# A change to a kernel

A Trainium2 kernel in raw Bass. Each change is traced through the code before it is run; then its result is given, and at the end why.

## The inputs

The reference program's inputs, by name, type and shape:

~~~text
x: float32 [8, 256, 256]
ctx_1024: float32 [8, 256, 256]
L0_attn_Wqkv: float32 [256, 768]
L0_attn_bqkv: float32 [768]
L0_attn_Wout: float32 [256, 256]
L0_attn_bout: float32 [256]
L0_xattn_Wq: float32 [256, 256]
L0_xattn_bq: float32 [256]
L0_xattn_Wk: float32 [256, 256]
L0_xattn_bk: float32 [256]
L0_xattn_Wv: float32 [256, 256]
L0_xattn_bv: float32 [256]
L0_xattn_Wo: float32 [256, 256]
L0_xattn_bo: float32 [256]
L0_ffn_W1: float32 [1024, 256]
L0_ffn_b1: float32 [1024]
L0_ffn_W2: float32 [256, 1024]
L0_ffn_b2: float32 [256]
L1_attn_W_write: float32 [256, 256]
L1_attn_W_read: float32 [256, 256]
L1_attn_decay: float32 [4]
L1_attn_log_alpha: float32 [4]
L1_xattn_W_qa: float32 [8, 256, 256]
L1_xattn_b_qa: float32 [8, 256]
L1_xattn_W_ka: float32 [8, 256, 256]
L1_xattn_b_ka: float32 [8, 256]
L1_xattn_W_va: float32 [8, 256, 256]
L1_xattn_b_va: float32 [8, 256]
L1_xattn_W_qt: float32 [8, 256, 256]
L1_xattn_b_qt: float32 [8, 256]
L1_xattn_W_kt: float32 [8, 256, 256]
L1_xattn_b_kt: float32 [8, 256]
L1_xattn_W_vt: float32 [8, 256, 256]
L1_xattn_b_vt: float32 [8, 256]
L1_xattn_W_o: float32 [8, 256, 256]
L1_xattn_b_o: float32 [8, 256]
L1_xattn_W_ffn: float32 [8, 256, 256]
L1_xattn_b_ffn: float32 [8, 256]
L1_xattn_gamma: float32 [8, 256]
L1_xattn_beta: float32 [8, 256]
L1_xattn_gating_factor: float32 [8]
L1_ffn_Wg: float32 [256, 8]
L1_ffn_bg: float32 [8]
L1_ffn_W1: float32 [8, 256, 1024]
L1_ffn_W2: float32 [8, 1024, 256]
L1_ffn_W3: float32 [8, 256, 1024]
~~~

## The kernel

This version passes the check below. Parts that the changes do not touch are left out, as marked.

~~~python
import numpy as np
import concourse.bass as bass
from concourse import mybir
from concourse.alu_op_type import AluOpType as ALU
from collections import namedtuple
from contextlib import ExitStack
F32 = mybir.dt.float32
BF16 = mybir.dt.bfloat16
I32 = mybir.dt.int32
U32 = mybir.dt.uint32
ACT = mybir.ActivationFunctionType
AX = mybir.AxisListType
# ... lines 13 to 15 left out
D = 256
NT = T // P
# ... lines 18 to 47 left out
TOPK = 2
SLOTS = 256
SHIFTS = (7, 8)
TILES = 24
TABLE = TILES
PIECES_OF_TILE = 6
ST = SLOTS // P
PAIR_TILES, SINGLE_TILES = 15, 9
SIZES = [1 if i % 2 == 0 and i // 2 < SINGLE_TILES - 1 or i == TILES - 1 else ST for i in range(TILES)]
assert TILES == PAIR_TILES + SINGLE_TILES and SIZES.count(1) == SINGLE_TILES and PAIR_TILES * ST + SINGLE_TILES >= TOK * TOPK // P + E - 1
COLUMN = [PAIR_TILES + SIZES[:i].count(1) if SIZES[i] == 1 else SIZES[:i].count(ST) for i in range(TILES)]
# ... lines 59 to 144 left out
    0x3 1x2 0x2 1x2 0x4 1x14 0x2 1x6 0x1 1x2 0x4 1x1 0x6 1x1 0x1 1x7 0x1 1x1 0x5 1x1 0x5 1x1 0x2 1x4 0x1 1x2 0x2 1x6 0x1
    1x1 0x4 1x4 0x2 1x3 0x1 1x1 0x1 1x2 0x2 1x1 0x2 1x1 0x1 1x1 0x12 1x3 0x1 1x1 0x1 1x12 0x10 1x1 0x3 1x10 0x1 1x1 0x1
    1x3 4x1 1x1 4x1 0x1 4x1 0x2 1x1 0x3 4x2 1x1 4x1 0x1 1x1 0x1 1x1 0x1 1x1 0x8 1x1 0x6 1x1 0x21 1x1 0x3 1x1 0x9 1x1 0x5
    1x8 0x3 1x18 0x7 1x2 0x20 1x1 0x2 1x9 0x7 1x12 0x3 1x32 0x1 1x7 0x1 1x2 0x2 1x3 0x2 1x1 0x2 1x1 0x2 1x2 0x1 1x2 0x3
    1x2 0x2 1x2 0x2 1x1 0x11 1x3 0x3 1x2 0x2 1x2 0x4 1x14 0x2 1x6 0x1 1x2 0x1 1x1 0x7 1x1 0x2 1x2 0x1 1x6 0x1 1x1 0x5 1x1
    0x7 1x4 0x1 1x2 0x2 1x6 0x1 1x1 0x4 1x4 0x2 1x3 0x1 1x1 0x1 1x2 0x2 1x1 0x2 1x1 0x1 1x1 0x12 1x3 0x1 1x1 0x1 1x12 0x10
    1x1 0x3 1x10 0x1 1x1 0x1 1x3 4x1 1x1 4x1 0x1 4x1 0x2 1x1 0x3 4x2 1x1 4x1 0x1 1x1 0x1 1x1 0x1 1x1 0x8 1x1 0x5 1x1 0x22
    1x1 0x3 1x1 0x9 1x1 0x5 1x8 0x2 1x18 0x28 1x2 0x2 1x10 0x7 1x12 0x3 1x32 0x1 1x7 0x1 1x2 0x2 1x3 0x2 1x1 0x2 1x1 0x2
    1x2 0x1 1x2 0x3 1x2 0x2 1x2 0x2 1x1 0x11 1x3 0x3 1x2 0x2 1x2 0x4 1x14 0x2 1x6 0x1 1x2 0x4 1x1 0x6 1x1 0x1 1x7 0x1 1x1
    0x5 1x1 0x5 1x1 0x2 1x4 0x1 1x2 0x2 1x6 0x1 1x1 0x4 1x4 0x2 1x3 0x1 1x1 0x1 1x2 0x2 1x1 0x2 1x1 0x1 1x1 0x12 1x3 0x1
    1x1 0x1 1x12 0x10 1x1 0x3 1x10 0x1 1x1 0x1 1x3 4x1 1x1 4x1 1x1 4x4 2x1 3x1""",
    "dve": """0x7 1x3 0x2 1x2 0x3 3x2 0x4 1x1 0x5 1x1 0x8 3x1 0x2 3x1 1x17 3x1 1x1 3x1 1x1 3x1 1x5 0x1 3x3 0x2 3x1 0x5 3x1 0x1 3x5
    1x1 0x4 1x2 3x1 1x5 3x1 1x4 3x1 0x1 1x2 0x5 1x4 3x1 0x5 1x1 0x41 1x8 0x2 1x2 0x1 1x8 0x1 1x2 0x1 1x26 0x1 1x3 0x1 1x1
    0x3 1x1 0x7 1x1 0x5 1x1 0x5 1x20 0x6 1x3 0x2 1x1 0x2 1x1 0x1 1x1 0x1 1x3 0x1 1x1 0x1 1x1 0x2 1x1 0x1 1x1 0x1 1x1 0x1
    1x3 0x2 1x2 0x2 1x2 0x4 1x1 0x2 1x1 0x5 1x2 0x6 1x2 0x5 1x2 0x2 1x2 0x1 1x3 0x2 1x4 0x5 1x1 0x5 1x21 0x1 1x1 0x4 1x1
    0x3 1x2 0x1 1x1 4x3 0x1 4x1 0x3 4x2 1x1 0x5 1x1 0x4 1x1 0x5 1x1 0x8 4x2 0x2 4x2 1x1 4x1 1x2 4x1 1x10 0x1 1x5 0x6 1x2
    0x1 1x1 0x1 1x1 0x3 1x1 0x7 1x5 0x19 1x1 0x1 1x16 0x22 1x1 0x4 1x9 0x2 1x2 0x1 1x8 0x1 1x2 0x1 1x26 0x1 1x3 0x1 1x1
    0x3 1x1 0x7 1x1 0x10 1x21 0x6 1x3 0x2 1x1 0x2 1x1 0x1 1x1 0x1 1x3 0x1 1x1 0x1 1x1 0x2 1x1 0x1 1x1 0x1 1x1 0x1 1x3 0x1
    1x2 0x2 1x1 0x4 1x1 0x2 1x1 0x5 1x2 0x6 1x2 0x5 1x2 0x2 1x2 0x1 1x3 0x2 1x4 0x5 1x1 0x5 1x21 0x1 1x1 0x4 1x1 0x3 1x2
    0x1 1x1 4x3 0x1 4x2 0x3 4x2 1x1 0x5 1x1 0x4 1x1 0x5 1x1 0x8 4x3 0x2 4x2 1x1 4x1 1x2 4x1 1x10 0x1 1x5 0x7 1x2 0x1 1x1
    0x2 1x1 0x7 1x1 0x1 1x5 0x19 1x1 0x1 1x16 0x5 1x1 0x21 1x9 0x2 1x2 0x1 1x8 0x1 1x2 0x1 1x26 0x1 1x3 0x1 1x1 0x3 1x1
    0x7 1x1 0x10 1x21 0x6 1x3 0x2 1x1 0x2 1x1 0x1 1x1 0x1 1x4 0x1 1x1 0x1 1x1 0x2 1x1 0x2 1x2 0x1 1x2 0x1 1x2 0x2 1x1 0x4
    1x1 0x2 1x1 0x5 1x2 0x6 1x2 0x5 1x2 0x2 1x2 0x1 1x3 0x2 1x4 0x5 1x1 0x5 1x21 0x1 1x1 0x4 1x1 0x3 1x2 0x1 1x1 4x3 0x1
    4x2 0x3 4x2 1x1 0x5 1x1 0x4 1x1 0x5 1x1 0x8 4x3 0x2 4x2 1x1 4x1 1x2 4x1 1x10 0x1 1x5 0x6 1x2 0x1 1x1 0x1 1x1 0x3 1x1
    0x7 1x5 0x19 1x1 0x1 1x16 0x22 1x1 0x4 1x9 0x2 1x2 0x1 1x8 0x1 1x2 0x1 1x26 0x1 1x3 0x1 1x1 0x3 1x1 0x7 1x1 0x10 1x21
    0x6 1x3 0x2 1x1 0x2 1x1 0x1 1x1 0x1 1x3 0x1 1x1 0x1 1x1 0x2 1x1 0x1 1x1 0x1 1x1 0x1 1x3 0x1 1x2 0x2 1x1 0x4 1x1 0x2
    1x1 0x5 1x2 0x6 1x2 0x5 1x2 0x2 1x2 0x1 1x3 0x2 1x4 0x5 1x1 0x5 1x21 0x1 1x1 0x4 1x1 0x3 1x2 0x1 1x1 4x3 1x1 4x2 1x1
    4x1 1x1 4x1 1x1 4x7 2x1""",
    "act": """0x6 3x2 0x1 1x4 0x5 3x1 1x3 0x6 1x5 0x8 1x5 0x2 1x1 0x1 1x7 0x2 1x1 0x1 1x6 0x3 1x2 0x12 1x13 0x4 1x4 0x14 1x1 0x2 1x5
    0x1 1x11 0x2 1x2 0x10 1x8 0x1 1x2 0x2 1x2 0x4 1x1 0x8 1x1 0x1 1x12 0x11 1x6 0x5 1x5 0x5 1x10 0x1 4x2 1x1 4x3 0x10 4x4
    0x1 1x2 0x5 1x3 0x8 1x5 0x9 1x4 0x2 1x2 0x1 1x8 0x2 1x6 0x7 1x15 0x4 1x4 0x14 1x1 0x2 1x5 0x1 1x11 0x2 1x2 0x10 1x8
    0x1 1x2 0x2 1x2 0x3 1x1 0x8 1x1 0x1 1x11 0x11 1x6 0x5 1x5 0x5 1x10 0x1 4x1 1x1 4x4 0x10 4x4 0x1 4x1 1x2 0x5 1x3 0x8
    1x5 0x9 1x4 0x2 1x2 0x1 1x8 0x3 1x6 0x6 1x15 0x4 1x4 0x14 1x1 0x2 1x5 0x1 1x11 0x2 1x2 0x9 1x1 0x1 1x9 0x3 1x2 0x3 1x1
    0x8 1x1 0x1 1x11 0x11 1x6 0x5 1x5 0x5 1x10 0x1 4x1 1x1 4x4 0x10 4x5 0x1 1x2 0x5 1x3 0x8 1x5 0x9 1x4 0x2 1x2 0x1 1x8
    0x2 1x6 0x7 1x15 0x4 1x4 0x14 1x1 0x2 1x5 0x1 1x11 0x2 1x2 0x10 1x8 0x1 1x2 0x2 1x2 0x3 1x1 0x8 1x1 0x1 1x11 0x11 1x6
    0x5 1x5 0x5 1x10 0x1 4x1 1x1 4x9 2x1""",
    "pool": """1x2 0x4 1x2 4x3 0x3 1x3 0x2 1x2 0x2 1x2 0x5 1x1 0x1 1x5 0x3 1x1 4x4 1x2 0x2 4x1 1x2 4x2 0x3 1x3 0x2 1x2 0x2 1x2 0x5
    1x1 0x1 1x5 0x3 1x1 4x3 1x2 0x2 4x1 1x2 4x2 0x3 1x3 0x2 1x2 0x2 1x2 0x5 1x1 0x1 1x5 0x3 1x1 4x3 1x2 0x2 4x1 1x2 4x2
    0x3 1x3 0x2 1x2 0x2 1x2 0x5 1x1 0x1 1x5 0x2 1x2 4x4 2x1 3x1""",
    "sp": """3x16 0x3 1x3 0x2 1x2 0x2 1x2 0x2 1x2 0x2 1x2 0x2 1x2 0x1 1x1 2x1""",
}
NORMS = 6
PER_BATCH = {"input_turned": 16, "input": 16, "context": 16, "stored": 16, "res": 5, "variance": NORMS, "rstd": NORMS, "normed": NORMS,
             "n_landmarks": 1, "n_half": 4, "n_neg": 1, "n_shift": 2 * PINV_ITERS, "n_zeros": 1, "n_exp2": 1, "n_a": 1, "n_answers": 1,
             "n_ones": 1,
# ... lines 190 to 196 stand in the diff
def words(kind, shape):
    n = int(np.prod(shape))
    n = n if kind == F32 else (n + 1) // 2
    return n + n % 2
def words_before(table, name):
    names = list(table)
    return words_of({n: table[n] for n in names[:names.index(name)]})
def words_of(table):
    return sum(words(kind, shape) for kind, *shape in table.values())
def carve(arena, sizes):
    at, out = 0, {}
    for name, (kind, *shape) in sizes.items():
        n = int(np.prod(shape))
        w = words(kind, shape)
        v = arena[:, at:at + w]
        if kind == BF16:
            v = v.bitcast(BF16)
        v = v[:, 0:n]
        if len(shape) == 2:
            v = v.rearrange("p (a b) -> p a b", a=shape[0])
        if len(shape) == 3:
            v = v.rearrange("p (a b c) -> p a b c", a=shape[0], b=shape[1])
        if len(shape) == 4:
            v = v.rearrange("p (a b c d) -> p a b c d", a=shape[0], b=shape[1], c=shape[2])
        out[name] = v
        at += w
    return out, at
NYSTROM = {
    "q": (F32, NC, T), "k": (F32, NC, T), "qb": (BF16, NC, T), "kb": (BF16, NC, T),
    "v": (F32, NT, H0, VW), "qs": (F32, NC, M), "ks": (F32, NC, M), "kl": (F32, NC, M),
    "qlm": (F32, NC, 2, M), "klm": (F32, NC, 2, M), "qlmb": (BF16, NC, 2, M), "klmb": (BF16, NC, 2, M),
    "mx1": (F32, GROUPS32, NT * 4), "mx3": (F32, GROUPS32, NC), "mx2": (F32, PAIRS), "sum2": (F32, PAIRS), "rs2": (F32, PAIRS),
    "neg": (BF16, 3, P), "negT": (BF16, 3, P), "ry": (F32, PAIRS),
    "a": (F32, PAIRS, M), "az": (F32, PAIRS, M + DH0), "aT": (F32, PAIRS, M), "jz": (F32, PAIRS, M + DH0),
    "jt": (F32, PAIRS, M), "wt": (F32, PAIRS, M), "g": (F32, PAIRS, ROWS32),
    "e1": (F32, GROUPS32, NC, T), "e3": (F32, GROUPS32, NT, NC * P),
}
HIGH, LOW = 0, 1
HALVES = (slice(0, M), slice(M, P))
TERMS = ((HIGH, HIGH), (HIGH, LOW), (LOW, HIGH))
SQUARE, WIDE = (F32, PAIRS, M), (F32, PAIRS, M + DH0)
PINV = {"q": {"qw": WIDE, "st": SQUARE}}
CS = [3.25 ** i for i in range(PINV_ITERS + 1)]
DILATED = {
    "qm": (F32, 2, NC, T), "k": (F32, NC, T), "qmb": (BF16, 2, NC, T), "kb": (BF16, NC, T),
# ... lines 242 to 262 left out
ROUTED = {
    "lg": (F32, NT, E), "top": (F32, NT, E), "topi": (U32, NT, E), "topf": (F32, NT, TOPK),
    "gap": (F32, NT), "exp": (F32, NT), "sum": (F32, NT), "wts": (F32, TOPK, NT), "hit": (F32, TOPK, NT, E), "selb": (BF16, NT, E),
    "rank": (F32, NT, E), "posf": (F32, TOPK, NT), "posi": (U32, TOPK, NT),
# ... lines 267 to 273 left out
ROWS = ("v0", "o0", "dv", "do", "ff2", "va", "vt", "go", "gf")
# ... lines 275 to 337 left out
def layers_programs(nc, a, shared, kept):
    ctx = ExitStack()
    with ctx:
# ... lines 341 to 345 left out
        def sem(name):
            if name not in sems:
                sems[name] = kept.enter_context(nc.semaphore(name))
            return sems[name]
        def side_by_side(name, widths, kind=F32, rows=1, room=None):
            total = sum(widths.values())
            whole = sb(name, [P, rows, total], kind) if room is None else room[:, None, 0:total]
            at, views = 0, {}
            for n, w in widths.items():
                views[n] = whole[:, :, at:at + w] if rows > 1 else whole[:, 0, at:at + w]
                at += w
            return whole, views
        slot_rows = sb_kept("slot_rows", [P, STREAMS, TOPK, NT, WIDE_ROW])
# ... lines 359 to 362 left out
        for group, names in GROUPS.items():
            whole_W[group], views = side_by_side("w_" + group, {n: MATRICES[n] for n in names}, rows=NC)
# ... lines 365 to 367 left out
        whole_rows, rows = side_by_side("rows", {n: D for n in ROWS})
# ... lines 369 to 393 left out
        psum = [ctx.enter_context(nc.psum_tensor(f"bank{i}", [P, 512], F32)) for i in range(8)]
        for s in range(STREAMS):
# ... lines 396 to 401 left out
            v["m"]["rows"] = slot_rows[:, s]
# ... lines 403 to 434 left out
        def act_setup(act):
            yield
            act.wait_ge(loaded["tables"], LOADED_TABLES)
            act.activation(small[:, 0:4], bias["decay"][:], ACT.Exp, scale=-1.0).then_inc(set_up_act, 1)
# ... lines 439 to 442 left out
            act.activation(small[:, 12:13], bias["gate"][:], ACT.Exp, scale=-1.0).then_inc(set_up_act, 1)
            for h in range(H1):
                act.activation(dec0[:, h, :], exponents, ACT.Exp, bias=bias["alpha"][:, h:h + 1],
                               scale=small[:, 8 + h:9 + h])
                act.activation(dec1[:, h, :], exponents[:, 0:P], ACT.Exp, bias=bias["alpha"][:, h:h + 1],
                               scale=small[:, 8 + h:9 + h]).then_inc(set_up_act, 1)
# ... lines 449 to 514 left out
        def pe_tokens(pe, bat, name, w, col, x, chunks=NC):
# ... lines 516 to 681 left out
        def dve_nystrom(dve, bat, link):
# ... lines 683 to 709 left out
            dve.tensor_tensor(n["v"][:, :, :, 0:DH0], b[:].rearrange("p (t h d) -> p t h d", t=NT, h=H0),
                              rows["v0"].rearrange("p (h d) -> p h d", h=H0)[:, None].to_broadcast([P, NT, H0, DH0]),
# ... lines 712 to 821 left out
        def act_nystrom(act, bat):
# ... lines 823 to 829 left out
            for m in range(NC):
                last = act.activation(n["k"][:, m, :], b[:, m * T:(m + 1) * T], ACT.Identity, bias=bias["k0"][:, m:m + 1])
# ... lines 832 to 834 left out
            act.copy(n["qb"][:], n["q"][:]).then_inc(sem(f"n_half{s}"), 1)
# ... lines 836 to 838 left out
            act.copy(n["kb"][:], n["k"][:]).then_inc(sem(f"n_half{s}"), 1)
            yield
            act.wait_ge(sem(f"n_landmarks{s}"), due("n_landmarks", bat, 1))
            act.copy(n["klmb"][:], n["klm"][:]).then_inc(sem(f"n_half{s}"), 1)
            act.copy(n["qlmb"][:], n["qlm"][:]).then_inc(sem(f"n_half{s}"), 1)
# ... lines 844 to 850 left out
            act.copy(n["negT"][:].rearrange("p a b -> p (a b)"), b[:, 0:3 * P // 2].bitcast(BF16))\
# ... lines 852 to 863 left out
            for g in range(2):
                yield
                b = bk.await_filled(act, f"n_aT_{g}")
                act.copy(n["aT"][:, 4 * g:4 * g + 4], b[:, 0:4 * M].rearrange("p (a m) -> p a m", m=M))\
                    .then_inc(bk.emptied(f"n_aT_{g}"), 1)
            yield
            for g in range(2):
                yield
                b = bk.await_filled(act, f"n_kz_{g}")
                act.copy(n["jz"][:, 4 * g:4 * g + 4], b[:, 0:4 * (M + DH0)].rearrange("p (a m) -> p a m", m=M + DH0))\
                    .then_inc(bk.emptied(f"n_kz_{g}"), 1)
            for i in range(PINV_ITERS):
# ... lines 876 to 878 left out
                for g in range(2):
                    yield
                    b = bk.await_filled(act, f"n_qw{i}_{g}")
                    act.copy(n["qw"][:, 4 * g:4 * g + 4, cols], b[:, 0:4 * width].rearrange("p (a m) -> p a m", m=width))\
# ... lines 883 to 885 left out
        def pool_nystrom(pool, bat):
# ... lines 887 to 897 left out
            if bat >= STREAMS:
                yield
                pool.wait_ge(sem(f"m_logits{s}"), due("m_logits", bat, 0))
            pool.tensor_tensor(out=v["res"][:], in0=v["x"][:], in1=rows["o0"][:, None, :].to_broadcast([P, NT, D]),
# ... lines 902 to 939 left out
        def act_norm(act, bat, name):
            s, v, bk = bat % STREAMS, st[bat], st[bat]["bk"]
            b = bk.await_filled(act, name)
            act.copy(x_of(bat), b[:].rearrange("p (c t) -> p c t", c=NC)).then_inc(bk.emptied(name), 1)
# ... lines 944 to 1076 left out
        def dve_dilated(dve, bat, link):
# ... lines 1078 to 1089 left out
            for u in range(2):
                own = n["v"][:, 0].rearrange("p t (e u w) -> p t e u w", u=2, w=ROWS32)[:, :, :, u, u * DH0:(u + 1) * DH0]
                last = dve.tensor_tensor(own, b[:].rearrange("p (t e u d) -> p t e u d", t=NT, u=2, d=DH0)[:, :, :, u],
                                         rows["dv"].rearrange("p (e u d) -> p e u d", u=2, d=DH0)[:, None, :, u]
# ... lines 1094 to 1159 left out
        def act_dilated(act, bat):
# ... lines 1161 to 1164 left out
            for m in range(NC):
                last = act.activation(n["k"][:, m, :], b[:, m * T:(m + 1) * T], ACT.Identity, bias=bias["dk"][:, m:m + 1])
# ... lines 1167 to 1169 left out
            act.copy(n["qmb"][:], n["qm"][:]).then_inc(sem(f"d_high{s}"), 1)
            yield
            bk.await_emptied(act, "d_k")
            act.copy(n["kb"][:], n["k"][:]).then_inc(sem(f"d_high{s}"), 1)
            yield
            b = bk.await_filled(act, "d_negT")
            act.copy(n["negT"][:].rearrange("p a b -> p (a b)"), b[:, 0:P].bitcast(BF16)).then_inc(bk.emptied("d_negT"), 1)
# ... lines 1177 to 1188 left out
            act.copy(n["coef"][:, 0:NC * T], b[:]).then_inc(bk.emptied("d_coef0"), 1)
            yield
            b = bk.await_filled(act, "d_coef12")
            act.copy(n["coef"][:, NC * T:], b[:, 0:NC * (P + M)]).then_inc(bk.emptied("d_coef12"), 1)
            yield
            b = bk.await_filled(act, "d_xT")
            act.copy(v["f"]["xb"][:, HIGH].rearrange("p c t -> p (c t)"), b[:]).then_inc(sem(f"f_half{s}"), 1)
        def pool_dilated(pool, bat):
# ... lines 1197 to 1200 left out
            pool.tensor_tensor(out=v["res"][:], in0=v["x"][:], in1=rows["do"][:, None, :].to_broadcast([P, NT, D]),
# ... lines 1202 to 1246 left out
        def act_ffn(act, bat):
# ... lines 1248 to 1250 left out
            for i in range(FC // 2):
# ... lines 1252 to 1259 left out
                act.copy(n["hb"][:, HIGH, 2 * i:2 * i + 2, :], n["h"][:, 2 * i:2 * i + 2, :]).then_inc(sem(f"f_high{s}"), 1)
# ... lines 1261 to 1277 left out
        def pool_ffn(pool, bat):
# ... lines 1279 to 1281 left out
            pool.tensor_tensor(out=v["res"][:], in0=v["x"][:], in1=rows["ff2"][:, None, :].to_broadcast([P, NT, D]),
# ... lines 1283 to 1321 left out
        def act_memory(act, bat):
# ... lines 1323 to 1326 left out
            act.copy(n["v"][:].rearrange("p t d -> p (t d)"), b[:]).then_inc(bk.emptied("r_v"), 1)
            yield
            b = bk.await_filled(act, "r_r")
            act.copy(n["r"][:].rearrange("p c t -> p (c t)"), b[:]).then_inc(bk.emptied("r_r"), 1)
# ... lines 1331 to 1440 left out
        def dve_gated(dve, bat, link):
# ... lines 1442 to 1454 left out
            for i, k in enumerate(("va", "vt")):
                yield
                b = bk.await_filled(dve, "g_" + k)
                dve.tensor_tensor(n["v"][:, 2 * i:2 * i + 2, :], b[:].rearrange("p (t d) -> p t d", t=NT),
                                  rows[k][:, None, :].to_broadcast([P, NT, D]), ALU.add).then_inc(bk.emptied("g_" + k), 1)
# ... lines 1460 to 1492 left out
            dve.tensor_tensor(n["f"][:], b[:].rearrange("p (t d) -> p t d", t=NT),
                              rows["gf"][:, None, :].to_broadcast([P, NT, D]), ALU.add).then_inc(bk.emptied("g_ffn"), 1)
# ... lines 1495 to 1499 left out
        def act_gated(act, bat):
# ... lines 1501 to 1503 left out
            def high(i):
                act.wait_ge(sem(f"g_sum{s}"), due("g_sum", bat, i + 1))
                act.copy(n["hb"][:, i], n["sum"][:, i].rearrange("p c t -> p (c t)"))\
                    .then_inc(sem(f"g_high{s}"), 1)
            for i, (key, _, scale) in enumerate(ROPES):
# ... lines 1509 to 1516 left out
                for m in range(NC):
                    last = act.activation(n["feat"][:, i % 2, m, :], b[:, m * T:(m + 1) * T], ACT.Identity,
                                          bias=bias[key][:, m:m + 1], scale=scale)
# ... lines 1520 to 1527 left out
            act.copy(n["negT"][:].rearrange("p a b -> p (a b)"), b[:, 0:P].bitcast(BF16)).then_inc(bk.emptied("g_negT"), 1)
# ... lines 1529 to 1538 left out
            for c in range(NC):
                last = act.activation(n["nT"][:, c, :], b[:, c * T:(c + 1) * T], ACT.Identity,
                                      bias=bias["beta"][:, c:c + 1], scale=bias["gamma"][:, c:c + 1])
            last.then_inc(bk.emptied("g_nT"), 1)
        def pool_gated(pool, bat):
# ... lines 1544 to 1547 left out
            pool.tensor_tensor(out=v["res"][:], in0=v["x"][:], in1=rows["go"][:, None, :].to_broadcast([P, NT, D]),
# ... lines 1549 to 1601 left out
                yield
                st[0]["bk"].await_done(sp, name)
                rooms = a["slots"][i * share * SLOTS:(i + 1) * share * SLOTS, :].rearrange("(n s) d -> n (s d)", s=SLOTS)
                sp.dma_start(rooms, a["C_empty"].rearrange("s d -> (s d)")[None].to_broadcast([share, SLOTS * WIDE_ROW]))\
                    .then_inc(sem("cleared"), 16)
            sp.dma_start(a["y"][TOK:TOK + SLOTS, :], a["C_empty"][:, 0:D]).then_inc(sem("cleared"), 16)
        def routed(bat, at):
            return place(bat, 422) + 1 + 9 * (bat % STREAMS) + 0.4 * at
        def pe_router(pe, bat):
            s, v, bk = bat % STREAMS, st[bat], st[bat]["bk"]
            n = v["m"]
            yield
            keep_busy(pe, bat, "m_xT")
            pe.wait_ge(sem(f"normed{s}"), due("normed", bat, 1 + 5))
            pe_transposes(pe, bat, "m_xT", v["y"])
            yield
            bk.await_emptied(pe, "m_xT")
            b = bk.claim(pe, "m_route")
            for t in range(NT):
                for c in range(NC):
                    last = pe.matmul(b[:, t * E:(t + 1) * E], n["xT"][:, c, t * P:(t + 1) * P], W["wg"][:, c, :],
                                     start=c == 0, stop=c == NC - 1)
            last.then_inc(sem(f"m_logits{s}"), 1)
            yield
            pe.wait_ge(sem(f"m_chosen{s}"), due("m_chosen", bat, 1))
            tri, onesb = consts["tri"], consts["onesb"]
            pe.matmul(b[:, 2 * E:3 * E], tri, n["selb"][:, 0, :], start=True, stop=True)
            pe.matmul(b[:, 3 * E:4 * E], tri, n["selb"][:, 1, :], start=True, stop=False)
            pe.matmul(b[:, 3 * E:4 * E], onesb, n["selb"][:, 0, :], start=False, stop=True)
            pe.matmul(b[:, 4 * E:5 * E], onesb, n["selb"][:, 0, :], start=True, stop=False)
            pe.matmul(b[:, 4 * E:5 * E], onesb, n["selb"][:, 1, :], start=False, stop=True).then_inc(bk.filled("m_route"), 1)
        def act_router(act, bat):
            s, v, bk = bat % STREAMS, st[bat], st[bat]["bk"]
            n = v["m"]
            yield
            b = bk.await_filled(act, "m_xT")
            act.copy(v["res"][:].rearrange("p t d -> p (t d)"), b[:]).then_inc(bk.emptied("m_xT"), 1)
            yield
            act.wait_ge(sem(f"m_gap{s}"), due("m_gap", bat, 1))
            act.activation(n["exp"][:], n["gap"][:], ACT.Exp).then_inc(sem(f"m_exp{s}"), 1)
            yield
            act.wait_ge(sem(f"m_weights{s}"), due("m_weights", bat, 1))
            if bat >= STREAMS:
                yield
# ... lines 1646 to 1655 stand in the diff
            n = v["m"]
            yield
            dve.wait_ge(sem(f"m_logits{s}"), due("m_logits", bat, 1))
            if bat >= STREAMS:
                yield
                dve.wait_ge(sem(f"m_sent{s}"), due("m_sent", bat, 0))
            b = bk.turn["m_route"][0]
            link(dve.tensor_tensor(n["lg"][:], b[:, 0:NT * E].rearrange("p (t e) -> p t e", e=E),
                                   bias["bg"][:, None, :].to_broadcast([P, NT, E]), ALU.add))
            for t in range(NT):
                last = dve.max(n["top"][:, t, :], n["lg"][:, t, :])
            link(last)
            dve.tensor_tensor(n["gap"][:], n["top"][:, :, 1], n["top"][:, :, 0], ALU.subtract).then_inc(sem(f"m_gap{s}"), 1)
            for t in range(NT):
                last = dve.max_index(n["topi"][:, t, :], n["top"][:, t, :], n["lg"][:, t, :])
            link(last)
            link(dve.tensor_copy(n["topf"][:], n["topi"][:, :, 0:TOPK]))
            for k in range(TOPK):
                last = dve.tensor_tensor(n["hit"][:, k], n["topf"][:, :, k, None].to_broadcast([P, NT, E]),
                                         consts["eids"][:, None, :].to_broadcast([P, NT, E]), ALU.is_equal)
            link(last)
            dve.tensor_tensor(n["selb"][:], n["hit"][:, 0], n["hit"][:, 1], ALU.add).then_inc(sem(f"m_chosen{s}"), 1)
            yield
            dve.wait_ge(sem(f"m_exp{s}"), due("m_exp", bat, 1))
            link(dve.tensor_scalar(n["sum"][:], n["exp"][:], 1.0, None, ALU.add))
            link(dve.reciprocal(n["wts"][:, 0, :], n["sum"][:]))
            dve.tensor_tensor(n["wts"][:, 1, :], n["exp"][:], n["wts"][:, 0, :], ALU.mult).then_inc(sem(f"m_weights{s}"), 1)
            yield
            bk.await_filled(dve, "m_route")
            if bat:
                yield
                dve.wait_ge(sem("m_run"), bat)
            link(dve.tensor_tensor(n["rank"][:], b[:, 2 * E:4 * E].rearrange("p (t e) -> p t e", e=E),
                                   run[:, None, :].to_broadcast([P, NT, E]), ALU.add))
            dve.tensor_tensor(run[:], run[:], b[:, 4 * E:5 * E], ALU.add).then_inc(sem("m_run"), 1)
            yield
            dve.wait_ge(sem("m_run"), bat + 1)
            for k in range(TOPK):
                last = dve.tensor_tensor(n["hit"][:, k], n["hit"][:, k], n["rank"][:], ALU.mult)
            last.then_inc(bk.emptied("m_route"), 1)
            yield
            bk.await_emptied(dve, "m_route")
            link(dve.tensor_reduce(n["posf"][:].rearrange("p k t -> p (k t)"), n["hit"][:].rearrange("p k t e -> p (k t) e"),
                                   axis=AX.X, op=ALU.add))
            dve.tensor_copy(n["posi"][:], n["posf"][:]).then_inc(sem(f"m_positions{s}"), 1)
        def pool_router(pool, bat):
            s, v = bat % STREAMS, st[bat]
            n = v["m"]
            yield
            tails = n["rows"][:, :, :, D:].rearrange("p k t i -> p k t i")
            if bat < STREAMS:
                yield
                pool.wait_ge(set_up, ALL_TERNARY)
                own = consts["ids"][:, s * NT:(s + 1) * NT]
                for k in range(TOPK):
                    last = pool.tensor_copy(tails[:, k], own[:, :, None].to_broadcast([P, NT, IDS]))
            else:
                yield
                pool.wait_ge(sem(f"m_sent{s}"), due("m_sent", bat, 0))
                for k in range(TOPK):
                    last = pool.tensor_tensor(out=tails[:, k], in0=tails[:, k],
                                              in1=consts["next_ids"][:, :, None].to_broadcast([P, NT, IDS]), op=ALU.add)
            last.then_inc(sem(f"m_ids{s}"), 1)
            yield
            if bat == 0:
# ... lines 1721 to 1730 stand in the diff
            t, _ = carve(e_room[:], {"c0": (F32, E), "ci": (F32, 3, E), "cf": (F32, 2, E), "part": (F32, E, E), "cum": (F32, 2, E),
                                     "pairs": (F32, E), "single": (F32, E), "step": (F32, E), "room": (F32, 2, E),
                                     "past": (F32, TABLE, E), "kept": (F32, TABLE, E), "start": (F32, 3, TABLE)})
            c0, cf, part, cum, pairs, single, step, room, past, kept, start = (t[n] for n in (
                "c0", "cf", "part", "cum", "pairs", "single", "step", "room", "past", "kept", "start"))
            ci = t["ci"].bitcast(I32)
            jids, jrows, upto = consts["jids"], consts["jrows"], consts["upto"].rearrange("p (a b) -> p a b", a=E)
            own = (slice(0, PAIR_TILES), slice(PAIR_TILES, TABLE))
            over = lambda v: v[:, None, :].to_broadcast([P, E, E])
            link(dve.scalar_tensor_tensor(c0[:], run[:], float(P - 1), consts["bases"], ALU.add, ALU.subtract))
            link(dve.tensor_copy(ci[:, 0, :], c0[:]))
            for k in range(2):
                last = dve.tensor_scalar(ci[:, 1 + k, :], ci[:, 0, :], SHIFTS[k], None, ALU.arith_shift_right)
            link(last)
            link(dve.tensor_copy(cf[:], ci[:, 1:3, :]))
            link(dve.tensor_tensor(part[:], over(cf[:, 1, :]), upto, ALU.mult))
            link(dve.tensor_reduce(cum[:, 0, :], part[:], axis=AX.X, op=ALU.add))
            link(dve.tensor_scalar(cum[:, 0, :], cum[:, 0, :], float(PAIR_TILES), None, ALU.min))
            dve.tensor_copy(pairs[:, 0:1], cum[:, 0, 0:1])
            link(dve.tensor_tensor(pairs[:, 1:E], cum[:, 0, 1:E], cum[:, 0, 0:E - 1], ALU.subtract))
            dve.tensor_scalar(step[:, E - 1:E], pairs[:, E - 1:E], -1.0, None, ALU.mult)
            dve.tensor_tensor(step[:, 0:E - 1], pairs[:, 1:E], pairs[:, 0:E - 1], ALU.subtract)
            dve.tensor_scalar(room[:, 0, :], pairs[:], -float(SLOTS), float(TOK), ALU.mult, ALU.add)
            link(dve.scalar_tensor_tensor(single[:], pairs[:], -2.0, cf[:, 0, :], ALU.mult, ALU.add))
            dve.tensor_tensor(part[:], over(single), upto, ALU.mult)
            link(dve.tensor_scalar(step[:], step[:], float(SLOTS), float(TOK), ALU.mult, ALU.add))
            dve.tensor_reduce(cum[:, 1, :], part[:], axis=AX.X, op=ALU.add)
            link(dve.scalar_tensor_tensor(room[:, 1, :], single[:], -float(P), step[:], ALU.mult, ALU.add))
            for k, cols in enumerate(own):
                last = dve.tensor_tensor(past[:, cols], jids[:, cols, None].to_broadcast([P, cols.stop - cols.start, E]),
                                         cum[:, k, None, :].to_broadcast([P, cols.stop - cols.start, E]), ALU.is_ge)
            link(last)
            for k, cols in enumerate(own):
                dve.tensor_tensor(kept[:, cols], past[:, cols], room[:, k, None, :].to_broadcast([P, cols.stop - cols.start, E]), ALU.mult)
            link(dve.tensor_reduce(start[:, 0], past[:], axis=AX.X, op=ALU.add))
            link(dve.tensor_reduce(start[:, 1], kept[:], axis=AX.X, op=ALU.add))
            dve.tensor_scalar(start[:, 0], start[:, 0], float(E - 1), None, ALU.min)
            link(dve.tensor_tensor(start[:, 2], jrows, start[:, 1], ALU.add))
            link(dve.tensor_scalar(start[:, 2, own[1]], start[:, 2, own[1]], room[:, 0, 0:1], float(TOK), ALU.subtract, ALU.add))
            link(dve.tensor_scalar(start[:, 2], start[:, 2], float(E * TOK), None, ALU.min))
            dve.tensor_copy(shared["expert"][:], start[:, 0])
            dve.tensor_copy(shared["row"][:], start[:, 2]).then_inc(sem("table"), 1)
        def routers(router, *args):
            for bat in range(BATCH):
                yield from router(*args[:1], bat, *args[1:])
# ... lines 1776 to 1815 left out
            for s in range(STREAMS):
                engine.wait_ge(sem(f"m_sent{s}"), due("m_sent", BATCH, 0))
        def await_table(engine):
            engine.wait_ge(sem("table"), 1)
        return Layers(sp_layers, pe_layers, dve_layers, act_layers, pool_layers, await_table, await_tokens_stored, await_rows_sent, psum)
Experts = namedtuple("Experts", "sp pe dve act pool")
def experts_programs(nc, a, shared, kept, layers):
    def sb(name, shape, dt=F32):
        return kept.enter_context(nc.sbuf_tensor(name, shape, dt))
    def sem(name):
        return kept.enter_context(nc.semaphore(name))
    ident = shared["ident"]
    z = sb("m_z", [P, TT, D])
    bank = layers.psum
    FE = HF // P
    raw = [[sb(f"e_raw{u}_{q}", [P, 1024]) for q in range(PIECES_OF_TILE)] for u in range(2)]
    xT_whole, h_whole = sb("e_xT_whole", [P, NC, P]), sb("e_h_whole", [P, FE, P])
    w13 = [sb(f"e_w13_{u}", [P, 2, 2, NC, HF], BF16) for u in range(2)]
    w2 = [sb(f"e_w2_{u}", [P, 2, FE, D], BF16) for u in range(2)]
    xe = [sb(f"e_x{u}", [P, ST, WIDE_ROW]) for u in range(2)]
    ids_next = [sb(f"e_ids_next{u}", [P, ST], U32) for u in range(2)]
    ids = [sb(f"e_ids{u}", [P, ST], U32) for u in range(2)]
    xeT = [sb(f"e_xT{u}", [P, 2, NC, SLOTS], BF16) for u in range(2)]
    h32 = [sb(f"e_h32_{b}", [P, SLOTS]) for b in range(4)]
    h = [sb(f"e_h{u}", [P, 2, FE, SLOTS], BF16) for u in range(2)]
    silu = [sb(f"e_silu{b}", [P, SLOTS]) for b in range(4)]
    yo = [sb(f"e_y{u}", [P, ST, D]) for u in range(2)]
    raw_in = [[sem(f"e_raw{u}_{q}") for q in range(4)] + [sem(f"e_raw{u}_late")] * 2 for u in range(2)]
    landed = lambda i, q: (16 if q < 4 else 32) * nth(i)
    split_high, split_low = sem("e_weights_high"), sem("e_weights_low")
    xl = [sem(f"e_rows{u}") for u in range(2)]
    tf, th = sem("e_turned"), sem("e_turned_high")
    te = [sem(f"e_turned_low{u}") for u in range(2)]
    hf, sd, hr = sem("e_hidden"), sem("e_silu"), sem("e_gated")
    hh, hl = sem("e_hidden_high"), sem("e_hidden_low")
    yf, ye = sem("e_answer"), sem("e_answer_sbuf")
    ys = [sem(f"e_added{u}") for u in range(2)]
    kept_ids, moved = sem("e_ids_kept"), sem("e_ids_moved")
    nth = lambda i: i // 2 + 1
    column = lambda i, f: FE * i + f + 1
    paired = lambda i: i < TILES and SIZES[i] == ST
    pair = lambda i: SIZES[:i].count(ST)
    parted = lambda i, f: FE * pair(i) + f + 1
    order_of_splits = []
    for i in range(TILES):
# ... lines 1861 to 1866 stand in the diff
        return w2[pair(i) % 2][:, part, 4 * (q - 4):4 * (q - 3), :].rearrange("p f d -> p (f d)")
    SPLIT_BESIDE, LATE = {1: 0, 3: 1, 5: 2, 7: 3}, (4, 5)
    def pool_experts(pool):
        def keep(i):
            u = i % 2
            pool.wait_ge(te[u], nth(i))
            pool.tensor_copy(ids_next[u][:, 0:SIZES[i]], xe[u][:, 0:SIZES[i], D]).then_inc(kept_ids, 1)
        def move(i):
            u = i % 2
            pool.wait_ge(kept_ids, i + 1)
# ... lines 1877 to 1885 stand in the diff
        keep(1)
        move(0)
        for i in range(TILES):
            if i + 2 < TILES:
                pool.wait_ge(moved, i + 1)
                keep(i + 2)
            if i:
                pool.wait_ge(ys[(i - 1) % 2], added(i - 1))
            if i + 1 < TILES:
                move(i + 1)
            add(i)
    def sp_experts(sp):
        def rows(i):
            u = i % 2
            row = sp.value_load(shared["row"][0:1, COLUMN[i]:COLUMN[i] + 1], min_val=0, max_val=E * TOK)
            if i >= 2:
                sp.wait_ge(kept_ids, i - 1)
            sp.dma_start(xe[u][:, 0:SIZES[i], :], a["slots"][bass.ds(row, SIZES[i] * P), :].rearrange("(t p) d -> p t d", p=P))\
                .then_inc(xl[u], 16)
        def weights(i, which):
            e = sp.value_load(shared["expert"][0:1, COLUMN[i]:COLUMN[i] + 1], min_val=0, max_val=E - 1)
            u = i % 2
            for q in which:
                if i >= 2 and paired(i - 2):
                    sp.wait_ge(split_low, done_pieces(i - 2, q))
                elif i >= 2 and q < 4:
                    sp.wait_ge(hf, column(i - 2, FE - 1))
                elif i >= 2:
                    sp.wait_ge(yf, i - 1)
                name, own = (("E1", "E1", "E3", "E3", "E2", "E2")[q], q % 2)
                sp.dma_start(raw[u][q][:], a[name][bass.ds(e, 1), :, own * 1024:(own + 1) * 1024].rearrange("o p n -> (o p) n"))\
                    .then_inc(raw_in[u][q], 16)
        layers.await_table(sp)
        weights(0, (0, 1))
        layers.await_tokens_stored(sp)
        layers.await_rows_sent(sp)
        rows(0)
        weights(0, (2, 3))
        rows(1)
        weights(1, (0, 1, 2, 3))
        weights(0, (4, 5))
        for i in range(TILES):
            if i + 2 < TILES:
                rows(i + 2)
            if i + 2 < TILES:
                weights(i + 2, (0, 1, 2, 3))
            if i + 1 < TILES:
                weights(i + 1, (4, 5))
    def pe_experts(pe):
        def turned(i):
            u = i % 2
            pe.wait_ge(xl[u], 16 * nth(i))
            if i >= 2:
                pe.wait_ge(te[u], nth(i - 2))
            for c in range(NC):
                for t in range(SIZES[i]):
                    last = pe.transpose(bank[4 + u][:, c * SLOTS + t * P:c * SLOTS + (t + 1) * P],
                                        xe[u][:, t, c * P:(c + 1) * P], ident[:])
            last.then_inc(tf, 1)
        def hidden(i):
            u, k, wide = i % 2, pair(i) % 2, SIZES[i] * P
            pe.wait_ge(te[u], nth(i))
            if paired(i):
                pe.wait_ge(split_low, done_pieces(i, 3))
            elif i:
                for q in range(4):
                    pe.wait_ge(raw_in[u][q], landed(i, q))
            for f in range(FE):
                b = f % 4
                if i or f >= 4:
                    pe.wait_ge(hr, column(i, f) - 4)
                for col, which in ((0, 0), (SLOTS, 1)):
                    if paired(i):
                        terms = [(w13[k][:, wp, which, c, f * P:(f + 1) * P], xeT[u][:, xp, c, :])
                                 for c in range(NC) for wp, xp in TERMS]
                    else:
                        terms = [(raw[u][2 * which + c][:, f * P:(f + 1) * P], xT_whole[:, c, :]) for c in range(NC)]
                    for j, (w, x) in enumerate(terms):
                        if i == 0 and f == 0:
                            pe.wait_ge(raw_in[0][2 * which + j], landed(0, 2 * which + j))
                        last = pe.matmul(bank[b][:, col:col + wide], w, x, start=j == 0, stop=j == len(terms) - 1)
                last.then_inc(hf, 1)
# ... lines 1968 to 1974 stand in the diff
            else:
                pe.wait_ge(hr, column(i, FE - 1))
                for q in (4, 5):
                    pe.wait_ge(raw_in[u][q], landed(i, q))
            for t in range(SIZES[i]):
                if paired(i):
                    terms = [(h[k][:, hp, f, t * P:(t + 1) * P], w2[k][:, wp, f, :]) for f in range(FE) for hp, wp in TERMS]
# ... lines 1982 to 1989 stand in the diff
        for i in range(TILES):
            if i + 1 < TILES:
                hidden(i + 1)
            if i + 2 < TILES:
                turned(i + 2)
            answer(i)
    def act_experts(act):
        def split(i, q):
            act.wait_ge(raw_in[i % 2][q], landed(i, q))
            act.copy(piece(HIGH, i, q), raw[i % 2][q][:]).then_inc(split_high, 1)
        def turned(i):
            u, wide = i % 2, SIZES[i] * P
            act.wait_ge(tf, i + 1)
            x = bank[4 + u][:].rearrange("p (c s) -> p c s", c=NC)[:, :, 0:wide]
            if paired(i):
                act.copy(xeT[u][:, HIGH], x).then_inc(th, 1)
            else:
                act.copy(xT_whole[:], x).then_inc(te[u], 1)
        def high(i, f):
            b = f % 4
            act.wait_ge(hr, column(i, f))
            act.copy(h[pair(i) % 2][:, HIGH, f, :], h32[b][:]).then_inc(hh, 1)
        def hidden(i):
            wide = SIZES[i] * P
            for f in range(FE):
                b = f % 4
                act.wait_ge(hf, column(i, f))
                act.activation(silu[b][:, 0:wide], bank[b][:, 0:wide], ACT.Silu).then_inc(sd, 1)
                if f and paired(i):
                    high(i, f - 1)
                if f in SPLIT_BESIDE and paired(i + 1):
                    split(i + 1, SPLIT_BESIDE[f])
            if paired(i):
# ... lines 2023 to 2031 stand in the diff
        for i in range(TILES):
            if i + 1 < TILES:
                hidden(i + 1)
            if i + 2 < TILES:
                turned(i + 2)
            if paired(i + 1):
                for q in LATE:
                    split(i + 1, q)
            answer(i)
    def dve_experts(dve):
        def split(i, q):
            dve.wait_ge(split_high, done_pieces(i, q))
            dve.tensor_tensor(piece(LOW, i, q), raw[i % 2][q][:], piece(HIGH, i, q), ALU.subtract).then_inc(split_low, 1)
        def turned(i):
            u = i % 2
            dve.wait_ge(th, pair(i) + 1)
            dve.tensor_tensor(xeT[u][:, LOW], bank[4 + u][:].rearrange("p (c s) -> p c s", c=NC), xeT[u][:, HIGH], ALU.subtract)\
                .then_inc(te[u], 1)
        def low(i, f):
            b, k = f % 4, pair(i) % 2
            dve.wait_ge(hh, parted(i, f))
            dve.tensor_tensor(h[k][:, LOW, f, :], h32[b][:], h[k][:, HIGH, f, :], ALU.subtract)\
                .then_inc(hl, 1)
        def hidden(i):
            wide = SIZES[i] * P
            for f in range(FE):
                b = f % 4
                dve.wait_ge(sd, column(i, f))
                gated = h32[b][:] if paired(i) else h_whole[:, f, :]
                dve.tensor_tensor(gated, bank[b][:, SLOTS:SLOTS + wide], silu[b][:, 0:wide], ALU.mult)\
                    .then_inc(hr, 1)
                if f and paired(i):
                    low(i, f - 1)
                if f in SPLIT_BESIDE and paired(i + 1):
                    split(i + 1, SPLIT_BESIDE[f])
            if paired(i):
                low(i, FE - 1)
        turned(1)
        hidden(0)
        for i in range(TILES):
            if i + 1 < TILES:
                hidden(i + 1)
            if paired(i + 2):
                turned(i + 2)
            if paired(i + 1):
# ... lines 2077 to 2115 left out
    def sp_final(sp):
        for i in (TILES - 2, TILES - 1):
# ... lines 2118 to 2126 left out
    def act_final(act):
        for i in range(EIGHTHS):
            act.wait_ge(shifted, i + 1)
            for t in range(i * q, (i + 1) * q):
                last = act.activation(z[:, t, :], z[:, t, :], ACT.Identity, scale=rstd[:, t:t + 1], bias=shifts[:, t:t + 1])
# ... lines 2132 to 2227 left out
~~~

## The check

Each version is built for the chip and then run in the instruction-level simulator with its race detector on. The run must end, and the outputs must be finite and agree with the reference within bounds. A version can fail by a data race, a semaphore race, a deadlock, NaN or inf, wrong values, a read of memory that it has not written, or a refusal by the build. The simulator fills memory that was never written with NaN and refuses most reads of bytes that still belong to an earlier tile.

## Change 1, to the kernel above

~~~diff
--- before.py
+++ after.py
@@ -190,7 +190,7 @@
              "d_high": 2, "d_neg": 1, "d_values": 2, "d_o": 1, "d_zeros": 1, "d_logs": 1, "d_weights": 2,
              "g_high": 4, "g_zeros": 1, "g_neg": 1, "g_cos": 4, "g_sum": 4,
              "f_half": 1, "f_high": 4, "f_low": 4,
-             "m_logits": 1, "m_gap": 1, "m_exp": 1, "m_weights": 1, "m_chosen": 1, "m_ids": 1, "m_scaled": 1, "m_positions": 1,
+             "m_logits": 1, "m_gap": 1, "m_exp": 1, "m_weights": 1, "m_chosen": 1, "m_ids": 1, "m_scaled": TOPK * NT, "m_positions": 1,
              "m_sent": 16 * TOPK * NT, "doubled": 1}
 def due(name, bat, count):
     return bat // STREAMS * PER_BATCH[name] + count
@@ -1646,10 +1646,10 @@
                 act.wait_ge(sem(f"m_sent{s}"), due("m_sent", bat, 0))
             for k in range(TOPK):
                 for t in range(NT):
-                    last = act.activation(n["rows"][:, k, t, 0:D], v["y"][:, t, :], ACT.Identity, scale=n["wts"][:, k, t:t + 1])
-            last.then_inc(sem(f"m_scaled{s}"), 1)
-            yield
-            act.wait_ge(sem(f"m_scaled{s}"), due("m_scaled", bat, 1))
+                    act.activation(n["rows"][:, k, t, 0:D], v["y"][:, t, :], ACT.Identity, scale=n["wts"][:, k, t:t + 1])\
+                        .then_inc(sem(f"m_scaled{s}"), 1)
+            yield
+            act.wait_ge(sem(f"m_scaled{s}"), due("m_scaled", bat, TOPK * NT))
             act.activation(v["y"][:], v["y"][:], ACT.Identity, scale=2.0).then_inc(sem(f"doubled{s}"), 1)
         def dve_router(dve, bat, link):
             s, v, bk = bat % STREAMS, st[bat], st[bat]["bk"]
@@ -1721,10 +1721,10 @@
                 yield
                 pool.wait_ge(sem("cleared"), 16 * (len(CLEARED_AFTER) + 1))
             pool.wait_ge(sem(f"m_ids{s}"), due("m_ids", bat, 1))
-            pool.wait_ge(sem(f"m_scaled{s}"), due("m_scaled", bat, 1))
             pool.wait_ge(sem(f"m_positions{s}"), due("m_positions", bat, 1))
             for k in range(TOPK):
                 for t in range(NT):
+                    pool.wait_ge(sem(f"m_scaled{s}"), due("m_scaled", bat, k * NT + t + 1))
                     pool.indirect_dma_start(out=a["slots"], out_offset=bass.IndirectOffsetOnAxis(n["posi"][:, k, t:t + 1], 0),
                                             in_=n["rows"][:, k, t, :], in_offset=None).then_inc(sem(f"m_sent{s}"), 16)
         def dve_table(dve, link):
@@ -1861,6 +1861,9 @@
         order_of_splits += [(i + 1, q) for q in range(4) if paired(i + 1)] + [(i, q) for q in (4, 5) if paired(i)]
     done_pieces = lambda i, q: order_of_splits.index((i, q)) + 1
     added = lambda i: 16 * sum(SIZES[i % 2:i + 1:2])
+    HALVED = max(i for i in range(TILES) if SIZES[i] == ST)
+    answer_bank = lambda i, t: bank[4 + i % 2] if i == HALVED and t else bank[6 + i % 2]
+    answered = lambda i, t: i + 1 + (i > HALVED or (i == HALVED and t == ST - 1))
     def piece(part, i, q):
         if q < 4:
             return w13[pair(i) % 2][:, part, q // 2, q % 2, :]
@@ -1877,9 +1880,9 @@
             pool.tensor_copy(ids[u][:, 0:SIZES[i]], ids_next[u][:, 0:SIZES[i]]).then_inc(moved, 1)
         def add(i):
             u = i % 2
-            pool.wait_ge(ye, i + 1)
             pool.wait_ge(moved, i + 1)
             for t in range(SIZES[i]):
+                pool.wait_ge(ye, answered(i, t if i == HALVED else SIZES[i] - 1))
                 pool.indirect_dma_start(out=a["x5"], out_offset=bass.IndirectOffsetOnAxis(ids[u][:, t:t + 1], 0),
                                         in_=yo[u][:, t, :], in_offset=None, compute_op=ALU.add).then_inc(ys[u], 16)
         keep(0)
@@ -1968,7 +1971,7 @@
         def answer(i):
             u, k = i % 2, pair(i) % 2
             if i >= 2:
-                pe.wait_ge(ye, i - 1)
+                pe.wait_ge(ye, answered(i - 2, SIZES[i - 2] - 1))
             if paired(i):
                 pe.wait_ge(hl, parted(i, FE - 1))
                 pe.wait_ge(split_low, done_pieces(i, 5))
@@ -1982,8 +1985,9 @@
                 else:
                     terms = [(h_whole[:, f, :], raw[u][4 + f // 4][:, f % 4 * D:(f % 4 + 1) * D]) for f in range(FE)]
                 for j, (x, w) in enumerate(terms):
-                    last = pe.matmul(bank[6 + u][:, t * D:(t + 1) * D], x, w, start=j == 0, stop=j == len(terms) - 1)
-            last.then_inc(yf, 1)
+                    last = pe.matmul(answer_bank(i, t)[:, t * D:(t + 1) * D], x, w, start=j == 0, stop=j == len(terms) - 1)
+                if i == HALVED or t == SIZES[i] - 1:
+                    last.then_inc(yf, 1)
         turned(0)
         turned(1)
         hidden(0)
@@ -2023,9 +2027,14 @@
                 high(i, FE - 1)
         def answer(i):
             u = i % 2
-            act.wait_ge(yf, i + 1)
             act.wait_ge(moved, i + 1)
-            act.copy(yo[u][:, 0:SIZES[i], :].rearrange("p t d -> p (t d)"), bank[6 + u][:, 0:SIZES[i] * D]).then_inc(ye, 1)
+            if i == HALVED:
+                for t in range(ST):
+                    act.wait_ge(yf, answered(i, t))
+                    act.copy(yo[u][:, t, :], answer_bank(i, t)[:, t * D:(t + 1) * D]).then_inc(ye, 1)
+            else:
+                act.wait_ge(yf, answered(i, SIZES[i] - 1))
+                act.copy(yo[u][:, 0:SIZES[i], :].rearrange("p t d -> p (t d)"), bank[6 + u][:, 0:SIZES[i] * D]).then_inc(ye, 1)
         turned(0)
         turned(1)
         hidden(0)
~~~

### Trace

1. Hunks in order.
   - `PER_BATCH["m_scaled"]` goes from 1 to `TOPK * NT`.
   - `act_router`: each of the `TOPK * NT` scalings into `n["rows"][:, k, t, 0:D]` increments `m_scaled`. The wait before doubling `v["y"]` goes to the full count.
   - `pool_router`: one `m_scaled` wait is removed ahead of the loop and one is put before each indirect DMA.
   - New `HALVED`, `answer_bank`, `answered`.
   - `add(i)`: the `ye` wait moves inside the t loop, after `moved`.
   - PE `answer`: the `ye` wait is restated, the bank is chosen by `answer_bank`, and `yf` rises twice for the halved tile.
   - ACT `answer`: `moved` is waited first. The halved tile gets two copies and two `ye` increments.

2. Counts for `m_scaled`. The psum split `b[:, m * T:(m + 1) * T]` over NC pieces of a 512-wide bank, and `g_ffn` viewed as `(t d)` with t=NT and d=D=256, give NT=2, so 4 increments per batch. `due` gives `bat // STREAMS * 4 + count`. First batch of a stream: waits 1, 2, 3, 4. Second: 5, 6, 7, 8. The ACT loop is k outer, t inner, and the Pool wait is `k * NT + t + 1`, so (0,0)→1, (0,1)→2, (1,0)→3, (1,1)→4. The nesting matches.

3. Can Pool's wait for 1 be met by some other increment? The only printed increments are on ACT. The Trainium skill's PSUM page says the ScalarE queue is strict FIFO and that an engine-attached update fires on completion, so value j means the first j scalings have finished. Same-engine runs of increments without waits already stand at `n_half`, for `klmb` and `qlmb`. The order comes from the FIFO.

4. Does a DMA now read bytes ACT is still writing? DMA (0,0) reads `n["rows"][:, 0, 0, :]`, while ACT may be writing `rows[:, 0, 1, 0:D]`. These are separate rows. The tail D: of the row comes from Pool under `m_ids`, still waited on. `posi` is under `m_positions`, still waited on. Both stand before the loop.

5. Reuse of `rows` in the next batch of the stream: ACT waits `m_sent` at `due("m_sent", bat, 0)`, which is 64 per earlier batch, all four DMAs at full count. An intermediate count of DMAs sharing a semaphore is never used.

6. Doubling `v["y"]` in place must follow all four reads of it. `act.wait_ge(..., due("m_scaled", bat, TOPK * NT))` asks for 4, the total. Had it stayed at 1 the write could meet the last reads; it did not. Other users of `m_scaled`, if any, would be in left-out lines; none is printed.

7. Deadlock in the router: Pool needs `m_positions` and then `m_scaled`. ACT's scaling needs `m_weights` and the older `m_sent`, neither of which depends on these new DMAs. No cycle.

8. SIZES: single for i = 0, 2, ..., 14 (8 tiles) and 23. Pairs: 1, 3, ..., 21 (11) plus 16, 18, 20, 22 (4), which is 15. So `HALVED` = 22 and u = 0. `answer_bank(22, 0)` = bank[6], `answer_bank(22, 1)` = bank[4]. Every other tile keeps bank[6 + u].

9. `answered`: tile 0→1, tile 21→22, (22,0)→23, (22,1)→24, (23,0)→25. PE increments of `yf`: tiles 0 to 21 give 22, tile 22 gives 23 and 24, tile 23 gives 25. ACT's `ye` follows the same 25. The numbers agree on both sides.

10. Old-style waits left in place: sp has `sp.wait_ge(yf, i - 1)` only when i-2 is single and q ≥ 4. Single i-2 with i ≤ 23 is at most 14, so the value is at most 15, under the shifted range. PE's own wait in answer(22) is `answered(20, 1)` = 21, and in answer(23) it is `answered(21, 1)` = 22. Both count completed copies of the previous user of banks 6 and 7.

11. Is bank[4] free when PE writes columns 256:512 for tile 22, t=1? Its users are `turned(i)` for even i. The last is turned(22), and turned(24) is never called because of `i + 2 < TILES`. Readers of turned(22) are ACT (`xeT` HIGH, increments `th`) and DVE (LOW, waits `th`, increments `te[0]`). PE's hidden(22) executes `pe.wait_ge(te[u], nth(i))`, so `te[0]` ≥ 12, before answer(22). `te[0]` gets one increment per even tile, and 0, 2, ..., 22 are 12 tiles. So both reads are done before the write.

12. Bank collisions: after `yf` = 23 ACT reads bank[6] while PE writes bank[4], which are different banks. The copy of bank[4] waits `yf` ≥ 24, after the last matmul of that group. PE goes on to answer(23) in bank[7]. hidden(23), in banks 0–3, was issued earlier. DVE has only banks 0–3 left in printed lines. Accumulation groups: each starts with `start=j == 0`, alone in its bank for t=1.

13. Do the source and output slices match? `answer_bank(i, t)[:, t * D:(t + 1) * D]` is written at 256:512 and ACT reads the same slice. The output `yo[u][:, t, :]` is [P, 256]. ScalarE reads PSUM and writes SBUF, which is legal, and matmul output to PSUM is fp32.

14. `yo[0]` before tile 22: ACT waits `moved` ≥ 23, which Pool issues as move(22) in its loop trip 21, after `ys[0]` ≥ `added(20)`. So the DMAs of tile 20 have finished reading it. Swapping `moved` before `yf` keeps both waits ahead of the copy. Can the swap hang? move(i) needs keep(i+1), which needs `te` for i+1, and ACT's turned(i+1) precedes answer(i) in its queue. It also needs add(i-2), hence ACT's answer(i-2), which is earlier. It closes without a cycle.

15. `add(22)`: t=0 waits 23 and reads `yo[0][:, 0]`, while ACT may write `yo[0][:, 1]`, disjoint. t=1 waits 24. For i=23 the wait is `answered(23, 0)` = 25. For other pairs both t wait i+1, the whole copy. The accumulating DMAs of tile 21 are closed by `pool.wait_ge(ys[(i - 1) % 2], added(i - 1))`. The two of tile 22 could already be in flight together.

16. ACT's later splits rely on answer's `yf` wait for PE having left `w2`. That wait still stands ahead of every copy, and for tile 22 no split follows. Lines 2077–2115 and 2132–2227 are left out, so a later PSUM user there cannot be examined.

17. Weighing: the riskiest new access is the write to bank[4] in answer(22). It is closed by `pe.wait_ge(te[u], nth(i))` in hidden(22). The finer `m_scaled` counts rest on ACT's FIFO and match one for one. No fault appears in printed lines, so the forecast is that the version passes. What remains is unseen users of `m_scaled`, `yf` or `ye`.

Verdict before the run: it passes the check (chance of passing: 90 in 100).

### Result

The version passed the check.

## Why change 1 passed

A near version failed with a data race:

~~~text
PsumBankConflict: PSUM bank conflict (core 0): Activation READ(bank6) and the earlier PE WRITE(bank6) both use PSUM bank 6, partitions 0-31, and nothing orders them: the earlier instruction is PE instruction #12392 and engine Activation is only synchronized with PE instructions through #12372.
Prior Instruction I-17174 :  PE Matmult out=[dt.float32@bank6_set+256:[[512, 128], [1, 256]]] in=[dt.bfloat16@e_w2_0_set+3584:[[4096, 128], [1, 256]], dt.bfloat16@e_h0_set+1664:[[4096, 128], [1, 128]]] start_tensor_calc=False stop_tensor_calc=False tile_size=(128, 128) tile_position=(0, 0) 
[cut]
~~~

From that version to this one:

~~~diff
--- before.py
+++ after.py
@@ -1863,4 +1863,5 @@
     added = lambda i: 16 * sum(SIZES[i % 2:i + 1:2])
     HALVED = max(i for i in range(TILES) if SIZES[i] == ST)
+    answer_bank = lambda i, t: bank[4 + i % 2] if i == HALVED and t else bank[6 + i % 2]
     answered = lambda i, t: i + 1 + (i > HALVED or (i == HALVED and t == ST - 1))
     def piece(part, i, q):
@@ -1985,5 +1986,5 @@
                     terms = [(h_whole[:, f, :], raw[u][4 + f // 4][:, f % 4 * D:(f % 4 + 1) * D]) for f in range(FE)]
                 for j, (x, w) in enumerate(terms):
-                    last = pe.matmul(bank[6 + u][:, t * D:(t + 1) * D], x, w, start=j == 0, stop=j == len(terms) - 1)
+                    last = pe.matmul(answer_bank(i, t)[:, t * D:(t + 1) * D], x, w, start=j == 0, stop=j == len(terms) - 1)
                 if i == HALVED or t == SIZES[i] - 1:
                     last.then_inc(yf, 1)
@@ -2031,5 +2032,5 @@
                 for t in range(ST):
                     act.wait_ge(yf, answered(i, t))
-                    act.copy(yo[u][:, t, :], bank[6 + u][:, t * D:(t + 1) * D]).then_inc(ye, 1)
+                    act.copy(yo[u][:, t, :], answer_bank(i, t)[:, t * D:(t + 1) * D]).then_inc(ye, 1)
             else:
                 act.wait_ge(yf, answered(i, SIZES[i] - 1))
~~~

The change could most easily have broken in the halved last pair tile, `HALVED` = 22. ACT copies its t=0 half after `yf` = 23 while PE is still accumulating t=1. Separate columns are not enough: the near version's message says both accesses "use PSUM bank 6" and "nothing orders them".

Its write is `bank6_set+256` from `e_h0_set+1664` and `e_w2_0_set+3584`, which decodes to t=1, f=6, high `h` by low `w2`. That is matmul 20 of the half's 24. ACT was synchronized only through #12372, and the write is #12392, also 20 on, so #12372 is likely the last matmul of t=0.

The line that prevents this is `bank[4 + i % 2] if i == HALVED and t else bank[6 + i % 2]`, which puts t=1 in bank 4. The rule comes from the message and from the Trainium skill's PSUM page: engines must be kept apart by bank and quadrant, not by address.

Bank 4 is free by then. Its last user is turned(22), and both its readers are covered by `pe.wait_ge(te[u], nth(i))` in hidden(22), where `te[0]` ≥ 12. In the kernel before the change a single `yf` after both halves kept ACT out of bank 6 until PE had finished.

The trace in hindsight. The forecast was right. Step 12 decided it: after `yf` = 23 ACT reads bank 6 while PE writes bank 4, and the near version shows the conflict when both use bank 6. Step 11 supports it: even tiles 0 to 22 are 12, so the `te[0]` wait covers both readers of bank 4. Recounted and right: 4 `m_scaled` increments per batch, 9 single and 15 pair tiles, `yf` and `ye` ending at 25. Step 16 left open a PSUM user in the omitted lines, and step 17 left open unseen users of `m_scaled`, `yf` or `ye`; the pass settles these for the checker only. The chip was not run.

To carry over. When one evacuation of a PSUM tile is split so that the first half is copied while the matmuls of the second continue, check that the halves lie in different banks (or at least in different quadrants), and that every reader of the borrowed bank is waited for before the first matmul into it.
